# A change to a kernel

A Trainium2 kernel in Tile for eight cores. Each change is traced through the code before it is run; then its result is given, and at the end why.

## The reference

~~~python
import numpy as np
import jax
import jax.numpy as jnp
def _softmax(x, axis=-1):
    return jax.nn.softmax(x, axis=axis)
def _gelu(x):
    return jax.nn.gelu(x, approximate=True)
def _silu(x):
    return jax.nn.silu(x)
def _sigmoid(x):
    return jax.nn.sigmoid(x)
def _layernorm(x, axis=-1, eps=1e-05):
    m = jnp.mean(x, axis=axis, keepdims=True)
    v = jnp.var(x, axis=axis, keepdims=True)
    return (x - m) / jnp.sqrt(v + eps)
def _scatter_add(tgt, idx, src, axis=0):
    return tgt.at[idx].add(src)
def _segment_sum(src, seg, n):
    return jax.ops.segment_sum(src, seg, n)
kernel_name = 'mk_seq_postln_d1_jaxref_r8_d1ba2f'
def setup_float32(seed: int=0):
    np.random.seed(seed)
    _w = jnp.asarray
    def _L0_attn_setup():
        import jax, jax.numpy as jnp
        import numpy as np
        HIDDEN = 512
        NUM_HEADS = 32
        HEAD_DIM = HIDDEN // NUM_HEADS
        def _fp8_roundtrip(x):
            return x.astype(jnp.float8_e4m3fn).astype(jnp.float32)
        key = jax.random.key(0)
        ks = jax.random.split(key, 10)
        B, S = (2, 512)
        hidden_states = jax.random.normal(ks[0], (B, S, HIDDEN), dtype=jnp.float32)
        scale = 0.02
        def lin(kw, kb):
            w = jax.random.normal(kw, (HIDDEN, HIDDEN), dtype=jnp.float32) * scale
            b = jax.random.normal(kb, (HIDDEN,), dtype=jnp.float32) * scale
            return (w, b)
        wq, bq = lin(ks[1], ks[2])
        wk, bk = lin(ks[3], ks[4])
        wv, bv = lin(ks[5], ks[6])
        wl, bl = lin(ks[7], ks[8])
        wq, bq = (_fp8_roundtrip(wq), _fp8_roundtrip(bq))
        wk, bk = (_fp8_roundtrip(wk), _fp8_roundtrip(bk))
        wv, bv = (_fp8_roundtrip(wv), _fp8_roundtrip(bv))
        return {'hidden_states': hidden_states, 'wq': wq, 'bq': bq, 'wk': wk, 'bk': bk, 'wv': wv, 'bv': bv, 'wl': wl, 'bl': bl}
    _L0_attn_in = _L0_attn_setup()
    def _L0_ffn_setup():
        import jax, jax.numpy as jnp
        import numpy as np
        import math
        B, S, IN, OUT = (4, 256, 512, 512)
        E, R, K = (8, 64, 128)
        SCALE = 64.0 / 64.0
        MULTIPLIER = 1.0
        key = jax.random.key(0)
        ks = jax.random.split(key, 6)
        return {'x': jax.random.normal(ks[0], (B, S, IN), jnp.float32), 'W_org': jax.random.normal(ks[1], (OUT, IN), jnp.float32) * 0.02, 'lora_down': jax.random.normal(ks[2], (E, IN, R), jnp.float32) * 0.02, 'lora_up': jax.random.normal(ks[3], (E, R, OUT), jnp.float32) * 0.02, 'lora_keys': jax.random.normal(ks[4], (E, K), jnp.float32), 'Wq': jax.random.normal(ks[5], (K, IN), jnp.float32) * 0.02}
    _L0_ffn_in = _L0_ffn_setup()
    _d = {'L0_attn_hidden_states': _L0_attn_in['hidden_states'], 'L0_attn_wq': _L0_attn_in['wq'], 'L0_attn_bq': _L0_attn_in['bq'], 'L0_attn_wk': _L0_attn_in['wk'], 'L0_attn_bk': _L0_attn_in['bk'], 'L0_attn_wv': _L0_attn_in['wv'], 'L0_attn_bv': _L0_attn_in['bv'], 'L0_attn_wl': _L0_attn_in['wl'], 'L0_attn_bl': _L0_attn_in['bl'], 'L0_ffn_W_org': _L0_ffn_in['W_org'], 'L0_ffn_lora_down': _L0_ffn_in['lora_down'], 'L0_ffn_lora_up': _L0_ffn_in['lora_up'], 'L0_ffn_lora_keys': _L0_ffn_in['lora_keys'], 'L0_ffn_Wq': _L0_ffn_in['Wq']}
    _x0 = _d['L0_attn_hidden_states']
    _d['L0_attn_hidden_states'] = jax.random.normal(jax.random.fold_in(jax.random.key(0), 1), (4, 256, 512), dtype=_x0.dtype)
    del _x0
    return _d
def reference_float32(L0_attn_hidden_states, L0_attn_wq, L0_attn_bq, L0_attn_wk, L0_attn_bk, L0_attn_wv, L0_attn_bv, L0_attn_wl, L0_attn_bl, L0_ffn_W_org, L0_ffn_lora_down, L0_ffn_lora_up, L0_ffn_lora_keys, L0_ffn_Wq):
    def _L0_attn_ref(hidden_states, wq, bq, wk, bk, wv, bv, wl, bl):
        import jax, jax.numpy as jnp
        import numpy as np
        HIDDEN = 512
        NUM_HEADS = 32
        HEAD_DIM = HIDDEN // NUM_HEADS
        def _fp8_roundtrip(x):
            return x.astype(jnp.float8_e4m3fn).astype(jnp.float32)
        B, S, E = hidden_states.shape
        H, D = (NUM_HEADS, HEAD_DIM)
        q = (hidden_states @ wq.T + bq).reshape(B, S, H, D)
        k = (hidden_states @ wk.T + bk).reshape(B, S, H, D)
        v = (hidden_states @ wv.T + bv).reshape(B, S, H, D)
        latent = hidden_states @ wl.T + bl
        scores = jnp.einsum('bshd,bstd->bsht', q, k) / np.sqrt(D).astype(np.float32)
        probs = jax.nn.softmax(scores, axis=-1)
        context = jnp.einsum('bsht,bstd->bshd', probs, v).reshape(B, S, E)
        return context
    def _L0_ffn_ref(x, W_org, lora_down, lora_up, lora_keys, Wq):
        import jax, jax.numpy as jnp
        import numpy as np
        import math
        B, S, IN, OUT = (4, 256, 512, 512)
        E, R, K = (8, 64, 128)
        SCALE = 64.0 / 64.0
        MULTIPLIER = 1.0
        base = jnp.einsum('bsi,oi->bso', x, W_org)
        q = jnp.einsum('bi,ki->bk', x.mean(axis=1), Wq)
        scores = jnp.einsum('bk,ek->be', q, lora_keys) / math.sqrt(K)
        coeffs = jax.nn.softmax(scores, axis=-1)
        h = jnp.einsum('bsi,eir->bser', x, lora_down)
        delta = jnp.einsum('be,bser,ero->bso', coeffs, h, lora_up)
        return base + delta * (SCALE * MULTIPLIER)
    x = L0_attn_hidden_states
    x = _layernorm(x + _L0_attn_ref(x, L0_attn_wq, L0_attn_bq, L0_attn_wk, L0_attn_bk, L0_attn_wv, L0_attn_bv, L0_attn_wl, L0_attn_bl), axis=-1)
    x = _layernorm(x + _L0_ffn_ref(x, L0_ffn_W_org, L0_ffn_lora_down, L0_ffn_lora_up, L0_ffn_lora_keys, L0_ffn_Wq), axis=-1)
    return x
_drawn_inputs = setup_float32
def setup_float32(seed=0):
    import zlib
    import numpy as np
    out = dict(_drawn_inputs(seed))
    spreads = {}
    factors = {'L0_attn_wq': 3.133,
     'L0_attn_bq': 8.0,
     'L0_attn_wk': 2.825,
     'L0_attn_bk': 8.0,
     'L0_attn_bv': 8.0,
     'L0_ffn_lora_keys': 8.0,
     'L0_ffn_Wq': 8.0}
    for name, (base, spread) in spreads.items():
        noise = np.random.default_rng([zlib.crc32(name.encode()), seed]).standard_normal(out[name].shape)
        drawn = base * np.exp(spread * noise) if base else spread * noise
        out[name] = jnp.asarray(drawn.astype(out[name].dtype))
    for name, factor in factors.items():
        out[name] = (out[name] * factor).astype(out[name].dtype)
    return out
def setup_inputs():
    return {k: jnp.asarray(v).astype(jnp.bfloat16) for k, v in setup_float32(0).items()}
def reference(**inputs):
    out = reference_float32(**{k: v.astype(jnp.float32) for k, v in inputs.items()})
    return jax.tree.map(lambda v: v.astype(jnp.bfloat16), out)
~~~

## The kernel

This version passes the check below.

~~~python
from contextlib import ExitStack
import concourse.bass as bass
import concourse.tile as tile
from concourse import mybir
from concourse.libnrt import get_dma_mask_from_physical, logical_to_physical_core_id
from concourse.masks import make_identity
BF = mybir.dt.bfloat16
F32 = mybir.dt.float32
ACT = mybir.ActivationFunctionType
ALU = mybir.AluOpType
AX = mybir.AxisListType
ET = mybir.EngineType
MESH = ("core_a", "core_b")
EPS = 1e-5
def input_shard_spec():
    return {"L0_attn_hidden_states": (MESH, "hbm", None)}
def _route(arm, rank):
    node = arm.logical - arm.logical % 8 + rank
    phys = logical_to_physical_core_id(node)
    return phys % 8, arm.pa.rid, get_dma_mask_from_physical(arm.pa.phys, phys)
def kernel(tc: tile.TileContext, ins: dict, outs: list) -> None:
    nc = tc.nc
    x_d = ins["L0_attn_hidden_states"][:].flatten_outer_dims()
    w_d = [ins["L0_attn_w" + c][:].rearrange("(p c) i -> p c i", c=4) for c in "qkv"]
    wo_d = ins["L0_ffn_W_org"][:]
    down_d = ins["L0_ffn_lora_down"][:]
    up_d = ins["L0_ffn_lora_up"][:]
    keys_d = ins["L0_ffn_lora_keys"][:]
    fq_d = ins["L0_ffn_Wq"][:]
    out_d = outs[0][:].flatten_outer_dims()
    with tc.sbuf_pool(name="sb", bufs=1) as sb, tc.psum_pool(name="ps", bufs=1) as psp:
        keep = [psp.tile([128, 512], F32, name="bank%d" % b) for b in range(4)]
        early = tc.psum_pool(name="early", bufs=1)
        pool = early.__enter__()
        bank = [pool.tile([128, 512], F32, name="early%d" % b) for b in range(4)] + keep
        half = [b[:].bitcast(BF) for b in bank]
        recv = sb.tile([128, 8], F32, name="recv")
        gath = [sb.tile([128, 512], BF, name="gath%d" % r) for r in range(8)]
        mine = sb.tile([128, 512], BF, name="mine")
        coll = tc.collective(
            replica_groups=[list(range(8))],
            shared_outs=[recv[:]] + [g[:] for g in gath[1:]],
            sems=8,
        )
        order = tc.manual_schedule(engines={ET.PE, ET.Activation, ET.DVE, ET.SP})
        with order, ExitStack() as stack:
            x = sb.tile([128, 512], BF, name="x")
            w = [sb.tile([128, 4, 512], BF, name="w%d" % j) for j in range(3)]
            wz = sb.tile([128, 512], BF, name="wz")
            nc.vector.memset(wz[:], 0.0)
            bias = [sb.tile([128, 512], BF, name="bias%d" % j) for j in range(3)]
            for j in range(3):
                nc.vector.memset(bias[j][:], 0.0)
            ones = sb.tile([128, 128], BF, name="ones")
            nc.vector.memset(ones[:], 1.0)
            ident = sb.tile([128, 128], BF, name="ident")
            make_identity(nc, ident[:])
            nc.sync.dma_start(out=x[:], in_=x_d)
            for j, (c, queue) in enumerate(zip("qkv", (nc.sync, nc.sync, nc.gpsimd))):
                queue.dma_start(out=bias[j][0:1, :], in_=ins["L0_attn_b" + c][:].unsqueeze(0))
            fq = sb.tile([128, 512], BF, name="fq")
            keys = sb.tile([8, 128], BF, name="keys")
            wo = sb.tile([128, 4, 512], BF, name="wo")
            down = sb.tile([128, 8, 4, 64], BF, name="down")
            up = sb.tile([128, 4, 512], BF, name="up")
            for j in range(1, 3):
                for hf in range(2):
                    nc.sync.dma_start(
                        out=w[j][:, hf * 2 : hf * 2 + 2], in_=w_d[j][:, hf * 2 : hf * 2 + 2]
                    )
            nc.sync.dma_start(out=wo[:], in_=wo_d.rearrange("(c p) i -> p c i", p=128))
            nc.sync.dma_start(out=fq[:], in_=fq_d)
            nc.sync.dma_start(out=keys[:], in_=keys_d)
            nc.sync.dma_start(
                out=down[:].rearrange("p e c r -> p e (c r)"),
                in_=down_d.rearrange("e (p c) r -> p e (c r)", c=4),
            )
            nc.sync.dma_start(
                out=up[:],
                in_=up_d.rearrange("e r o -> (e r) o").rearrange("(c p) o -> p c o", p=128),
            )
            eps = sb.tile([128, 1], F32, name="eps")
            nc.vector.memset(eps[:], EPS)
            V = sb.tile([128, 32, 17], BF, name="V")
            nc.vector.memset(V[:, :, 16:17], 1.0)
            pmask = sb.tile([128, 2], F32, name="pmask")
            nc.vector.tensor_reduce(
                out=pmask[:],
                in_=ident[:].rearrange("p (a par d) -> p par a d", par=2, d=16),
                axis=AX.XY,
                op=ALU.add,
            )
            cc = stack.enter_context(coll)
            sem_x, sem_g = cc.sems[0], cc.sems
            for hf in range(2):
                nc.scalar.dma_start(
                    out=w[0][:, hf * 2 : hf * 2 + 2], in_=w_d[0][:, hf * 2 : hf * 2 + 2]
                )
            nc.scalar.preload_act_table_set("natural_log_exp_and_others")
            def vcopy(out, in_):
                nc.vector.tensor_copy(out=out, in_=in_)
            def acopy(out, in_):
                nc.scalar.copy(out=out, in_=in_)
            def busy(b, n):
                for _ in range(n):
                    nc.tensor.matmul(
                        bank[b][:], lhsT=wz[:, 0:128], rhs=wz[:], start=True, stop=True
                    )
            PS = {(0, 0): 4, (0, 1): 5, (1, 0): 6, (1, 1): 7, (2, 0): 0, (2, 1): 1}
            TB = {(0, 0): 0, (0, 1): 2, (1, 0): 0, (1, 1): 2, (2, 0): 0, (2, 1): 2}
            ps = {
                key: bank[b][:, 0:256].rearrange("p (c n) -> p c n", c=2) for key, b in PS.items()
            }
            def bias_mm(j, hf, start):
                nc.tensor.matmul(
                    ps[j, hf],
                    lhsT=ident[:, 0:1].to_broadcast([128, 128]),
                    rhs=bias[j][:].rearrange("p (q c) -> p c q", c=4)[:, hf * 2 : hf * 2 + 2],
                    start=start,
                    stop=not start,
                )
            busy(7, 3)
            xT = sb.tile([128, 4, 128], BF, name="xT")
            xTj = sb.tile([128, 4, 128], BF, name="xTj")
            hx = [half[b][:, 0:512].rearrange("p (c n) -> p c n", c=4) for b in range(8)]
            idj = ident[:].rearrange("p (tb j r) -> p j tb r", tb=4, j=4)
            for ic in range(4):
                nc.tensor.transpose(
                    hx[ic // 2][:, ic % 2, :], x[:, ic * 128 : (ic + 1) * 128], ident[:]
                )
            for ic in range(4):
                nc.tensor.transpose(hx[2][:, ic, :], x[:, ic * 128 : (ic + 1) * 128], idj)
            vcopy(xT[:, 0:2], hx[0][:, 0:2])
            acopy(xT[:, 2:4], hx[1][:, 0:2])
            vcopy(xTj[:], hx[2])
            wT = {}
            def trans_w(j, hf):
                for ic in range(4):
                    hb = half[TB[j, hf] + ic // 2].rearrange("p (i k m) -> p i k m", i=4, k=2)
                    for k in range(2):
                        nc.tensor.transpose(
                            hb[:, ic % 2, k, :],
                            w[j][:, hf * 2 + k, ic * 128 : (ic + 1) * 128],
                            ident[:],
                        )
                wT[j, hf] = sb.tile([128, 4, 2, 128], BF, name="wT%d%d" % (j, hf))
            def evac_w(j, hf, part):
                b = TB[j, hf] + part
                (vcopy, acopy)[part](
                    wT[j, hf][:, part * 2 : part * 2 + 2].rearrange("p i k m -> p (i k m)"),
                    half[b][:, 0:512],
                )
            hd = [sb.tile([128, 32, 16], BF, name="hd%d" % j) for j in range(2)]
            tm = {}
            def proj_mm(j, hf, first=False, last=True, ics=range(4)):
                for ic in ics:
                    nc.tensor.matmul(
                        ps[j, hf],
                        lhsT=(xTj if j == 2 else xT)[:, ic, :],
                        rhs=wT[j, hf][:, ic],
                        start=first and ic == 0,
                        stop=last and ic == 3,
                    )
            def proj_tm(j, hf, eng):
                tm[j, hf] = sb.tile([128, 2, 128], BF, name="tm%d%d" % (j, hf))
                eng(tm[j, hf][:], ps[j, hf])
            def proj_hd(j, hf):
                if j < 2:
                    out = hd[j][:, :, hf * 8 : hf * 8 + 8].rearrange("p t (c q) -> p c q t", c=2)
                else:
                    out = V[:, :, 0:16].rearrange("p t (q c) -> p c q t", c=4)
                    out = out[:, hf * 2 : hf * 2 + 2]
                nc.vector.transpose(out=out, in_=tm[j, hf][:].rearrange("p c (h q) -> p c q h", q=4))
            def dT(j, jj, b, k):
                nc.tensor.transpose(
                    hx[b][:, k, :],
                    hd[j][:, jj * 8 : jj * 8 + 8, :].rearrange("p t d -> p (t d)"),
                    ident[:],
                )
            trans_w(0, 0)
            evac_w(0, 0, 0)
            evac_w(0, 0, 1)
            trans_w(0, 1)
            evac_w(0, 1, 0)
            evac_w(0, 1, 1)
            trans_w(1, 0)
            evac_w(1, 0, 0)
            evac_w(1, 0, 1)
            bias_mm(0, 0, True)
            proj_mm(0, 0)
            proj_tm(0, 0, acopy)
            trans_w(1, 1)
            evac_w(1, 1, 0)
            evac_w(1, 1, 1)
            proj_hd(0, 0)
            bias_mm(0, 1, True)
            proj_mm(0, 1)
            proj_tm(0, 1, acopy)
            proj_hd(0, 1)
            bias_mm(1, 0, True)
            proj_mm(1, 0)
            proj_tm(1, 0, acopy)
            proj_hd(1, 0)
            bias_mm(1, 1, True)
            proj_mm(1, 1)
            proj_tm(1, 1, acopy)
            proj_hd(1, 1)
            qs = sb.tile([128, 4, 128], BF, name="qs")
            for jj in range(4):
                dT(0, jj, 4, jj)
            acopy(qs[:], hx[4])
            trans_w(2, 0)
            evac_w(2, 0, 0)
            for jj in range(4):
                dT(1, jj, 5 + jj // 3, jj % 3)
            trans_w(2, 1)
            ks = sb.tile([128, 4, 4, 2, 32], BF, name="ks")
            for e in range(2):
                nc.vector.tensor_scalar(
                    out=ks[:, 0:3, :, e, :],
                    in0=hx[5][:, 0:3].rearrange("p j (tb t) -> p j tb t", tb=4),
                    scalar1=pmask[:, e : e + 1],
                    scalar2=None,
                    op0=ALU.mult,
                )
                nc.scalar.activation(
                    ks[:, 3:4, :, e, :],
                    hx[6][:, 0:1].rearrange("p j (tb t) -> p j tb t", tb=4),
                    ACT.Copy,
                    scale=pmask[:, e : e + 1],
                )
            evac_w(2, 1, 0)
            evac_w(2, 0, 1)
            evac_w(2, 1, 1)
            S = [bank[4 + rg] for rg in range(4)]
            for rg in range(4):
                for j in range(4):
                    for tb in range(4):
                        nc.tensor.matmul(
                            S[rg][tb * 32 : tb * 32 + 32, 0:256].rearrange(
                                "p (e j t) -> p j e t", e=2, j=4
                            )[:, j],
                            lhsT=qs[rg * 32 : rg * 32 + 32, j, tb * 32 : tb * 32 + 32],
                            rhs=ks[rg * 32 : rg * 32 + 32, j, tb],
                            start=j == 0,
                            stop=False,
                            skip_group_check=True,
                        )
            nm = sb.tile([128, 4, 8], BF, name="nm")
            P = [sb.tile([128, 2, 128], BF, name="P%d" % rg) for rg in range(4)]
            PT = sb.tile([128, 4, 2, 128], BF, name="PT")
            def neg_max(rg):
                nc.vector.tensor_reduce(
                    out=nm[:, rg, :],
                    in_=S[rg][:, 0:256].rearrange("p (s t) -> p s t", t=32),
                    axis=AX.X,
                    op=ALU.max,
                    negate=True,
                )
            def sub_max(rg, act=True):
                nc.tensor.matmul(
                    S[rg][:, 0:256],
                    lhsT=ident[:],
                    rhs=nm[:, rg, :].unsqueeze(2).to_broadcast([128, 8, 32]),
                    start=False,
                    stop=True,
                    skip_group_check=True,
                )
                if act:
                    exp_p(rg)
            def exp_p(rg):
                nc.scalar.activation(
                    P[rg][:].rearrange("p b m -> p (b m)"), S[rg][:, 0:256], ACT.Exp, scale=0.25
                )
            def trans_p(rg):
                for e in range(2):
                    nc.tensor.transpose(hx[4 + rg][:, e, :], P[rg][:, e, :], ident[:])
            proj_mm(2, 0, first=True, last=False)
            bias_mm(2, 0, False)
            keysT = sb.tile([128, 2, 2, 4], BF, name="keysT")
            kps = bank[2][:, 0:16]
            for k in range(4):
                nc.tensor.matmul(
                    kps[:, k * 4 : k * 4 + 4],
                    lhsT=keys[:],
                    rhs=ident[0:8, (k // 2 + k) % 2 : 8 : 2],
                    start=True,
                    stop=True,
                )
            nc.scalar.activation(
                keysT[:].rearrange("p k m c -> p (k m c)"), kps, ACT.Copy,
                scale=128.0**-0.5 / 256.0,
            )
            proj_tm(2, 0, acopy)
            gps = bank[2][:, 64:128].rearrange("p (c e) -> p c e", c=4)
            gT = sb.tile([128, 4, 16], BF, name="gT")
            proj_mm(2, 1, first=True, last=False, ics=(0, 1))
            for c in range(4):
                nc.tensor.matmul(
                    gps[:, c, :],
                    lhsT=fq[:, c::4],
                    rhs=keysT[:].rearrange("p k m c -> p (k m c)"),
                    start=True,
                    stop=True,
                )
            acopy(gT[:], gps)
            neg_max(0)
            sub_max(0)
            neg_max(1)
            proj_mm(2, 1, first=False, last=False, ics=(2, 3))
            sub_max(1)
            bias_mm(2, 1, False)
            proj_tm(2, 1, acopy)
            for rg in range(2, 4):
                neg_max(rg)
                sub_max(rg)
                trans_p(rg - 2)
            proj_hd(2, 0)
            vcopy(PT[:, 0], hx[4][:, 0:2])
            proj_hd(2, 1)
            acopy(PT[:, 1], hx[5][:, 0:2])
            trans_p(2)
            vcopy(PT[:, 2], hx[6][:, 0:2])
            trans_p(3)
            acopy(PT[:, 3], hx[7][:, 0:2])
            early.__exit__(None, None, None)
            xv = x[:].rearrange("p (h d) -> p h d", d=16)
            dh = [slice(0, 8), slice(8, 16)]
            Y = [keep[2 + hf][:, 0:256].rearrange("p (h d) -> p h d", d=8) for hf in range(2)]
            def trans_wo(c, b):
                for oc in range(4):
                    nc.tensor.transpose(hx[b][:, oc, :], wo[:, oc, c::4], ident[:])
            def evac_wo(c, b):
                acopy(woT[:, c], half[b][:, 0:512])
            with tc.psum_pool(name="mid", bufs=1) as mid:
                O = mid.tile([128, 4, 512], F32, name="O")
                for rg in range(4):
                    for e in range(2):
                        for tb in range(4):
                            for j in range(4):
                                a = rg * 2 + e
                                nc.tensor.matmul(
                                    O[tb * 32 : tb * 32 + 32, j, a * 17 : a * 17 + 17],
                                    lhsT=PT[j * 32 : j * 32 + 32, rg, e, tb * 32 : tb * 32 + 32],
                                    rhs=V[j * 32 : j * 32 + 32, tb * 8 + a, :],
                                    start=True,
                                    stop=True,
                                )
                for hf in range(2):
                    nc.tensor.matmul(
                        Y[hf], lhsT=ident[:], rhs=xv[:, :, dh[hf]], start=True, stop=False
                    )
                woT = sb.tile([128, 4, 512], BF, name="woT")
                for c in range(2):
                    trans_wo(c, 4 + c)
                    evac_wo(c, 4 + c)
                rinv = sb.tile([128, 4, 8], F32, name="rinv")
                C = sb.tile([128, 4, 8, 16], BF, name="C")
                Ov = O[:, :, 0:136].rearrange("p j (a d) -> p j a d", d=17)
                nc.vector.reciprocal(rinv[:], Ov[:, :, :, 16])
                for hf in range(2):
                    ds = slice(hf * 8, hf * 8 + 8)
                    nc.vector.tensor_tensor(
                        out=C[:, :, :, ds],
                        in0=Ov[:, :, :, ds],
                        in1=rinv[:].unsqueeze(3).to_broadcast([128, 4, 8, 8]),
                        op=ALU.mult,
                    )
            ctx = sb.tile([128, 32, 16], BF, name="ctx")
            late = tc.psum_pool(name="late", bufs=1)
            pool = late.__enter__()
            bank = [pool.tile([128, 512], F32, name="late%d" % b) for b in range(4)] + keep
            half = [b[:].bitcast(BF) for b in bank]
            hx = [h[:, 0:512].rearrange("p (c n) -> p c n", c=4) for h in half]
            def busy2(b, n):
                for _ in range(n):
                    nc.tensor.matmul(
                        bank[b][:], lhsT=wz[:, 0:128], rhs=wz[:], start=True, stop=True
                    )
            st = sb.tile([128, 2, 6], F32, name="sta")
            ybf = sb.tile([128, 512], BF, name="ybf")
            Z = [bank[2 + hf][:, 0:256].rearrange("p (h d) -> p h d", d=8) for hf in range(2)]
            for hf in range(2):
                nc.tensor.matmul(
                    Z[hf], lhsT=ident[:], rhs=xv[:, :, dh[hf]], start=True, stop=False
                )
            for hf in range(2):
                ds = dh[hf]
                nc.vector.transpose(
                    out=ctx[:, :, ds].rearrange("p h d -> p d h"),
                    in_=C[:].rearrange("p j a d -> p d (j a)")[:, ds],
                )
                for t in (Y, Z):
                    nc.tensor.matmul(
                        t[hf], lhsT=ident[:], rhs=ctx[:, :, ds], start=False, stop=True
                    )
                acopy(ybf[:].rearrange("p (h d) -> p h d", d=16)[:, :, ds], Z[hf])
            trans_wo(2, 0)
            gsp = bank[3][:, 256:272]
            for c in range(4):
                nc.tensor.matmul(gsp, lhsT=ones[:], rhs=gT[:, c, :], start=c == 0, stop=c == 3)
            trans_wo(3, 1)
            gsum = sb.tile([128, 16], BF, name="gsum")
            for hf in range(2):
                nc.vector.bn_stats(out=st[:, hf, :], in_=keep[2 + hf][:, 0:256])
            mv = sb.tile([128, 2], F32, name="mva")
            nc.vector.bn_aggr(out=mv[:], in_=st[:])
            yc = sb.tile([128, 512], BF, name="yc")
            lv = sb.tile([128, 2], F32, name="lv")
            r = sb.tile([128, 1], BF, name="r")
            nrm = sb.tile([128, 1], BF, name="nrm")
            negm = sb.tile([128, 1], F32, name="negm")
            nc.scalar.activation(lv[:, 0:1], mv[:, 1:2], ACT.Ln, bias=eps[:])
            nc.scalar.activation(r[:], lv[:, 0:1], ACT.Exp, scale=-0.5)
            nc.vector.tensor_scalar(
                out=yc[:], in0=ybf[:], scalar1=mv[:, 0:1], scalar2=None, op0=ALU.subtract
            )
            nc.vector.tensor_scalar(
                out=negm[:], in0=mv[:, 0:1], scalar1=-1.0, scalar2=None, op0=ALU.mult
            )
            for q in range(2):
                vcopy(woT[:, 2, q * 256 : q * 256 + 256], half[0][:, q * 256 : q * 256 + 256])
            nc.scalar.activation(nrm[:], r[:], ACT.Copy, scale=negm[:])
            acopy(gsum[:], gsp)
            ycT = sb.tile([128, 4, 128], BF, name="ycT")
            for c in range(2):
                nc.tensor.transpose(hx[4][:, c, :], yc[:, c::4], ident[:])
            for c in range(4):
                nc.tensor.matmul(
                    bank[2][:, c : c + 1], lhsT=ybf[:, c::4], rhs=r[:], start=True, stop=True
                )
            for c in range(2, 4):
                nc.tensor.transpose(hx[5][:, c - 2, :], yc[:, c::4], ident[:])
            acopy(ycT[:, 0:2], hx[4][:, 0:2])
            yb = sb.tile([128, 4], BF, name="yb")
            vcopy(yb[:], bank[2][:, 0:4])
            for q in range(2):
                vcopy(woT[:, 3, q * 256 : q * 256 + 256], half[1][:, q * 256 : q * 256 + 256])
            acopy(ycT[:, 2:4], hx[5][:, 0:2])
            U = [bank[b][:, 0:256] for b in (6, 7)]
            os = [slice(0, 256), slice(256, 512)]
            for hf in range(2):
                nc.tensor.matmul(U[hf], lhsT=ident[:], rhs=yc[:, os[hf]], start=True, stop=False)
            sc = bank[3][:, 0:16]
            nc.tensor.matmul(
                sc, lhsT=nrm[:].to_broadcast([128, 128]), rhs=gsum[:], start=True, stop=False
            )
            for c in range(4):
                nc.tensor.matmul(
                    sc,
                    lhsT=yb[:, c : c + 1].to_broadcast([128, 128]),
                    rhs=gT[:, c, :],
                    start=False,
                    stop=c == 3,
                )
            part = sb.tile([128, 8], F32, name="part")
            vcopy(part[0:64, :], sc[0:64, 0:8])
            vcopy(part[64:128, :], sc[64:128, 8:16])
            n_x = None
            for arm in tc.SwitchCoreId([ET.Pool], n=128):
                pid, rid, mask = _route(arm, (arm.logical % 8) ^ 1)
                mask &= -mask
                n_x = bin(mask).count("1")
                cc.remote_dma(
                    recv[:], part[:], remote_sem=sem_x, pid=pid, routing_id=rid, dma_engine_mask=mask
                )
            cc.wait_inc(sem_x, n_x, acquire=[recv[:]])
            h = sb.tile([128, 512], BF, name="h")
            for hf, b in enumerate((0, 2)):
                for ic in range(4):
                    nc.tensor.matmul(
                        bank[b][:, 0:256].rearrange("p (e r) -> p e r", e=4),
                        lhsT=ycT[:, ic, :],
                        rhs=down[:, hf * 4 : hf * 4 + 4, ic, :],
                        start=ic == 0,
                        stop=ic == 3,
                    )
                (vcopy, acopy)[hf](h[:, hf * 256 : hf * 256 + 256], bank[b][:, 0:256])
            hb = [hx[(4, 5)[c % 2]][:, c // 2, :] for c in range(4)]
            def base_mm(ic):
                for hf in range(2):
                    nc.tensor.matmul(
                        U[hf], lhsT=ycT[:, ic, :], rhs=woT[:, ic, os[hf]], start=False, stop=False
                    )
            base_mm(0)
            for c in range(4):
                nc.tensor.transpose(hb[c], h[:, c * 128 : c * 128 + 128], ident[:])
                if c % 2:
                    base_mm(c // 2 + 1)
            base_mm(3)
            eps2 = sb.tile([128, 1], F32, name="eps2")
            nc.vector.tensor_scalar(
                out=eps2[:], in0=mv[:, 1:2], scalar1=EPS, scalar2=EPS, op0=ALU.add, op1=ALU.mult
            )
            tot = sb.tile([128, 8], F32, name="tot")
            gm = sb.tile([128, 1], F32, name="gm")
            nc.vector.tensor_tensor_reduce(
                out=tot[:], in0=part[:], in1=recv[:], scale=-1.0, scalar=3.0e38,
                op0=ALU.add, op1=ALU.min, accum_out=gm[:],
            )
            ge = sb.tile([128, 8], F32, name="ge")
            gs = sb.tile([128, 1], F32, name="gs")
            nc.scalar.activation(ge[:], tot[:], ACT.Exp, bias=gm[:], scale=-1.0, accum_out=gs[:])
            cf = sb.tile([128, 4], F32, name="cf")
            nc.vector.reciprocal(gs[:], gs[:])
            nc.scalar.activation(cf[:], ge[:, 0:4], ACT.Copy, scale=gs[:])
            hT = [sb.tile([128, 128], BF, name="hT%d" % c) for c in range(4)]
            for c in (0, 2):
                nc.vector.tensor_scalar(
                    out=hT[c][:],
                    in0=hb[c],
                    scalar1=ge[:, c : c + 1],
                    scalar2=gs[:],
                    op0=ALU.mult,
                    op1=ALU.mult,
                )
                nc.scalar.activation(
                    hT[c + 1][:], hb[c + 1], ACT.Copy, scale=cf[:, c + 1 : c + 2]
                )
            st2 = sb.tile([128, 2, 6], F32, name="stb")
            for c, hf in ((0, 0), (1, 0), (0, 1), (2, 0), (3, 0), (1, 1), (2, 1), (3, 1)):
                nc.tensor.matmul(
                    U[hf],
                    lhsT=hT[c][:],
                    rhs=up[:, c, hf * 256 : hf * 256 + 256],
                    start=False,
                    stop=c == 3,
                )
            ubf = sb.tile([128, 512], BF, name="ubf")
            for hf in range(2):
                nc.vector.bn_stats(out=st2[:, hf, :], in_=U[hf])
                acopy(ubf[:, os[hf]], U[hf])
            mv2 = sb.tile([128, 2], F32, name="mvb")
            nc.vector.bn_aggr(out=mv2[:], in_=st2[:])
            r2 = sb.tile([128, 1], F32, name="r2")
            nc.scalar.activation(lv[:, 1:2], mv2[:, 1:2], ACT.Ln, bias=eps2[:])
            nc.scalar.activation(r2[:], lv[:, 1:2], ACT.Exp, scale=-0.5)
            nc.vector.tensor_scalar(
                out=mine[:],
                in0=ubf[:],
                scalar1=mv2[:, 0:1],
                scalar2=r2[:],
                op0=ALU.subtract,
                op1=ALU.mult,
            )
            for arm in tc.SwitchCoreId([ET.Pool, ET.SP, ET.Activation], n=128):
                rk = arm.logical % 8
                if rk:
                    if rk % 2 == 0:
                        nc.gpsimd.tensor_copy(out=mine[0:1, 0:1], in_=mine[0:1, 0:1])
                    pid, rid, mask = _route(arm, 0)
                    cc.remote_dma(
                        gath[rk][:], mine[:], remote_sem=sem_g[rk], pid=pid, routing_id=rid,
                        dma_engine_mask=mask,
                    )
                else:
                    nc.sync.dma_start(out=out_d[0:128, :], in_=mine[:])
                    for k, s in enumerate((1, 3, 5, 4, 7, 2, 6)):
                        src = logical_to_physical_core_id(arm.logical + s)
                        n = bin(get_dma_mask_from_physical(src, arm.pa.phys)).count("1")
                        cc.wait_inc(sem_g[s], n, acquire=[gath[s][:]])
                        q = nc.scalar if k in (1, 3) else nc.sync
                        q.dma_start(out=out_d[s * 128 : (s + 1) * 128, :], in_=gath[s][:])
            late.__exit__(None, None, None)
~~~

## The check

Each version is built for the chip and then run in the instruction-level simulator with its race detector on. The run must end, and the outputs must be finite and agree with the reference within bounds. A version can fail by a data race, a semaphore race, a deadlock, NaN or inf, wrong values, a read of memory that it has not written, or a refusal by the build. The simulator fills memory that was never written with NaN and refuses most reads of bytes that still belong to an earlier tile. Tile gives a tile its slot at its first write; tiles of one tag take their slots in the order in which the code first writes them, while other ready work may be reordered; a deadlock over slots is found when the kernel is built.

## Change 1, to the kernel above

~~~diff
--- before.py
+++ after.py
@@ -213,6 +213,7 @@
             evac_w(2, 0, 0)
             for jj in range(4):
                 dT(1, jj, 5 + jj // 3, jj % 3)
+            evac_w(2, 0, 1)
             trans_w(2, 1)
             ks = sb.tile([128, 4, 4, 2, 32], BF, name="ks")
             for e in range(2):
@@ -230,8 +231,22 @@
                     scale=pmask[:, e : e + 1],
                 )
             evac_w(2, 1, 0)
-            evac_w(2, 0, 1)
             evac_w(2, 1, 1)
+            keysT = sb.tile([128, 2, 2, 4], BF, name="keysT")
+            kps = bank[7][:, 256:272]
+            for k in range(4):
+                nc.tensor.matmul(
+                    kps[:, k * 4 : k * 4 + 4],
+                    lhsT=keys[:],
+                    rhs=ident[0:8, (k // 2 + k) % 2 : 8 : 2],
+                    start=True,
+                    stop=True,
+                )
+            nc.scalar.activation(
+                keysT[:].rearrange("p k m c -> p (k m c)"), kps, ACT.Copy,
+                scale=128.0**-0.5 / 256.0,
+            )
+            proj_mm(2, 0, first=True, last=False)
             S = [bank[4 + rg] for rg in range(4)]
             for rg in range(4):
                 for j in range(4):
@@ -275,26 +290,10 @@
             def trans_p(rg):
                 for e in range(2):
                     nc.tensor.transpose(hx[4 + rg][:, e, :], P[rg][:, e, :], ident[:])
-            proj_mm(2, 0, first=True, last=False)
             bias_mm(2, 0, False)
-            keysT = sb.tile([128, 2, 2, 4], BF, name="keysT")
-            kps = bank[2][:, 0:16]
-            for k in range(4):
-                nc.tensor.matmul(
-                    kps[:, k * 4 : k * 4 + 4],
-                    lhsT=keys[:],
-                    rhs=ident[0:8, (k // 2 + k) % 2 : 8 : 2],
-                    start=True,
-                    stop=True,
-                )
-            nc.scalar.activation(
-                keysT[:].rearrange("p k m c -> p (k m c)"), kps, ACT.Copy,
-                scale=128.0**-0.5 / 256.0,
-            )
             proj_tm(2, 0, acopy)
-            gps = bank[2][:, 64:128].rearrange("p (c e) -> p c e", c=4)
+            gps = bank[7][:, 320:384].rearrange("p (c e) -> p c e", c=4)
             gT = sb.tile([128, 4, 16], BF, name="gT")
-            proj_mm(2, 1, first=True, last=False, ics=(0, 1))
             for c in range(4):
                 nc.tensor.matmul(
                     gps[:, c, :],
@@ -304,25 +303,28 @@
                     stop=True,
                 )
             acopy(gT[:], gps)
+            proj_mm(2, 1, first=True, last=False, ics=(0, 1))
             neg_max(0)
             sub_max(0)
+            proj_mm(2, 1, first=False, last=False, ics=(2, 3))
             neg_max(1)
-            proj_mm(2, 1, first=False, last=False, ics=(2, 3))
             sub_max(1)
             bias_mm(2, 1, False)
-            proj_tm(2, 1, acopy)
-            for rg in range(2, 4):
-                neg_max(rg)
-                sub_max(rg)
-                trans_p(rg - 2)
+            neg_max(2)
+            sub_max(2)
+            trans_p(0)
+            neg_max(3)
+            sub_max(3)
+            trans_p(1)
+            trans_p(2)
             proj_hd(2, 0)
-            vcopy(PT[:, 0], hx[4][:, 0:2])
+            proj_tm(2, 1, vcopy)
             proj_hd(2, 1)
+            acopy(PT[:, 0], hx[4][:, 0:2])
             acopy(PT[:, 1], hx[5][:, 0:2])
-            trans_p(2)
             vcopy(PT[:, 2], hx[6][:, 0:2])
             trans_p(3)
-            acopy(PT[:, 3], hx[7][:, 0:2])
+            vcopy(PT[:, 3], hx[7][:, 0:2])
             early.__exit__(None, None, None)
             xv = x[:].rearrange("p (h d) -> p h d", d=16)
             dh = [slice(0, 8), slice(8, 16)]
~~~

### Trace

1. The diff, hunk by hunk.
   - Hunk 1: `evac_w(2, 0, 1)` moves ahead of `trans_w(2, 1)`. It touches bank 1 and `wT[2,0]`.
   - Hunk 2: the old `evac_w(2, 0, 1)` goes. `keysT`, `kps` and its four matmuls move ahead of the score loop, with `kps = bank[7][:, 256:272]` instead of bank 2. `proj_mm(2, 0, first=True, last=False)` also moves ahead of the score loop (bank 0).
   - Hunk 3: the old copies of these go. `gps` becomes `bank[7][:, 320:384]` instead of bank 2. The first half of `proj_mm(2, 1)` leaves its place before the `gps` loop.
   - Hunk 4: that half now follows `acopy(gT[:], gps)`; the max/subtract/transpose sequence is unrolled. `proj_tm(2, 1)` goes to VectorE, `PT[:, 0]` to ScalarE and `PT[:, 3]` to VectorE; `trans_p(2)` comes earlier.

2. Hunk 1: does the earlier evacuation read finished data? `TB[2,0] = 0`, so part 1 is bank 1, which `trans_w(2, 0)` writes for ic = 2, 3. That call stands before. `trans_w(2, 1)` uses banks 2 and 3, so nothing overwrites bank 1 in between. Closed.

3. Hunk 2, early `proj_mm(2, 0)`: it writes `ps[2,0]`, bank 0 columns 0:256, and reads `wT[2,0]` and `xTj`. Parts 0 and 1 of `wT[2,0]` are both evacuated above it. Bank 0 was last read by `evac_w(2, 0, 0)`, and Tile orders that read before the write. Its group stays open until `bias_mm(2, 0, False)`; do matmuls between them touch bank 0? The score loop writes `bank[4 + rg]`, banks 4 to 7. None does, so the bias adds to an intact sum.

4. Hunk 2, `kps` in bank 7: `PS[1,1] = 7`, so bank 7 last held the k projection, read by `proj_tm(1, 1, acopy)` earlier. `dT(1, ...)` uses `5 + jj // 3`, banks 5 and 6 only. The four matmuls each have `start=True` on 4 columns of 256:272, complete in themselves. Clearing bits between them leaves data alone, and nothing accumulates in bank 7 yet. The ScalarE read follows. `keys` is loaded by `nc.sync.dma_start(out=keys[:], ...)`, and `keysT` is assigned before its uses. Closed.

5. Score loop on bank 7, rg = 3. For j = 0 and tb = 0..3 each matmul writes 32 partitions with `start=j == 0` true, so each clears its own quadrant of the bank. For j = 1, 2, 3, `start=False` meets clear bits on fresh columns and overwrites. After j = 3 all of columns 0:256 hold q·k scores and their bits are set. `stop=False`: the group is still open, because `sub_max(3)` must add `-max` with `start=False`.

6. Hunk 3, `gps` in bank 7. Program order on TensorE under `tc.manual_schedule(engines={ET.PE, ...})`: the score loop, `bias_mm(2, 0, False)`, then four `gps[:, c, :]` matmuls with `start=True, stop=True`, columns 320+16c to 336+16c, 128 partitions. Only much later comes `sub_max(3)`. Are the disjoint columns 320:384 versus 0:256 enough? The Trainium skill's PSUM page states that a first matmul clears the written-bits over the entire 2 KiB bank in every quadrant it writes, whichever columns it names, while leaving data. Output here spans M = 128 partitions (`lhsT=fq[:, c::4]`, 128 columns), hence all four quadrants. The first `gps` matmul therefore clears the bits of S[3] columns 0:256. The scores remain readable, but their bits are now clear.

7. Does anything set them again before `sub_max(3)`? Later `gps` matmuls set only columns 320:384. `proj_mm(2, 1)` and `bias_mm(2, 1)` write bank 1; `sub_max(0..2)` write banks 4, 5, 6; `trans_p(0)` writes bank 4. None writes bank 7 columns 0:256. VectorE's `neg_max(3)` only reads.

8. The consequence: `neg_max(3)` reads true scores and gives `nm[:, 3, :] = -max`. Then `sub_max(3)` issues `S[rg][:, 0:256]` with `start=False` onto clear bits, so it overwrites. S[3] becomes `-max`, broadcast over 32 columns, instead of `score - max`. `exp_p(3)` yields exp(-0.25·max), the same for all 32 t of each slot.

9. Does the result stay finite? P[3] is positive and uniform over t. The sum comes from the ones column of V, and `nc.vector.reciprocal(rinv[:], Ov[:, :, :, 16])` divides by 32 times that constant. The softmax for rg = 3 becomes a plain mean over the 32 heads, for slots a = 6, 7 of every tb: a quarter of the tokens. The reference weights q and k are scaled up by about 3, so the true softmax is not near uniform. The context of those rows differs by a large part of its own size, and the first layernorm carries that on. The magnitude is well beyond rounding.

10. Does the passing program confirm this clearing for bank 7? `proj_mm(1, 1)` left bits set on columns 0:256 there. Scores for j = 1..3 come out right only if the j = 0 start clears columns it does not write. So the bank-wide clear is already needed by the score loop itself.

11. Banks 4 to 6: no new start enters them between scores and `sub_max`, so rg = 0, 1, 2 stay right.

12. Hunk 4, remaining order. `proj_tm(2, 1, vcopy)` follows `bias_mm(2, 1, False)` and precedes `proj_hd(2, 1)`; VectorE and ScalarE may both read PSUM and write SBUF. `trans_p(2)` follows `sub_max(2)` with its exp. `trans_p(3)` writes bf16 columns 0:256 of bank 7, fp32 columns 0:128, after `exp_p(3)` has read. ScalarE order keysT, tm, gT, exp 0..3, PT 0, PT 1 waits only on TensorE work issued earlier; no cycle. `acopy(gT[:], gps)` and the neighbouring bank 7 accesses get Tile's bank-level ordering, so no collision.

13. Weighing: the only fault is the open S[3] group losing its bits to `gps`. It is fixed by TensorE program order, so it occurs on every schedule, and the PSUM page notes that such a mistake raises no error, only wrong numbers. A refusal by a group check is possible but less likely, since the S matmuls carry `skip_group_check=True`. The forecast is finite, wrong values.

Verdict before the run: it gives wrong values (chance of passing: 4 in 100).

### Result

The version gave wrong values.

~~~text
AssertionError: relative error 9.396166e-02 > 2e-2
assert 0.09396166014294964 < 0.02
~~~

## Trying a fix

Steps 6 to 8 found this fault: the `gps` starts in `bank[7]` clear the bits of `S[3]`, so `sub_max(3)` overwrites its scores, and the relative error of 9.396166e-02 exceeds 2e-2. `gps` needs a bank without an open group; bank 2, its former home, has none.

~~~diff
--- before.py
+++ after.py
@@ -293,5 +293,5 @@
             bias_mm(2, 0, False)
             proj_tm(2, 0, acopy)
-            gps = bank[7][:, 320:384].rearrange("p (c e) -> p c e", c=4)
+            gps = bank[2][:, 64:128].rearrange("p (c e) -> p c e", c=4)
             gT = sb.tile([128, 4, 16], BF, name="gT")
             for c in range(4):
~~~

Bank 7 then receives no start between the score loop and `sub_max(3)`, so `-max` is added to intact scores. Bank 2 was last read by `evac_w(2, 1, 0)`, which stands earlier, and `acopy(gT[:], gps)` reads it before `early` closes. `kps` may stay in bank 7, since its matmuls precede the scores. The open sums in banks 0 and 1 meet no foreign start. A second hidden fault is unlikely, because the failing run ended without a race report. Chance of passing: 95 in 100.

The patched version passed the check.

The run confirms that moving `gps` out of bank 7 brings the values within bounds; it was not run on a chip. The patch cures the fault and adds no order of its own. It gives up only the change's new bank for `gps`; `kps` stays in bank 7. The `gps` loop could instead stay in bank 7 if it moved ahead of the score loop, beside `keysT`; no run tested that.

## Why change 1 failed

The rule is the one that step 6 takes from the Trainium skill's PSUM page: a first matmul clears the written-bits by bank and quadrant, not by column. Before the change, `gps` and `kps` both lay in bank 2, where no group was open, so nothing cleared the bits of S[3] before `sub_max(3)`. A chip would give wrong numbers too: that page measured the rule on trn2.

The trace in hindsight. The forecast was right, by the true cause. Step 6 decided it, and steps 7 to 9 carried it to a finite, uniform P[3]. The recount agrees: 4 times 16 columns fill 320:384, four j of 64 columns fill 0:256, and 8 of each 32 tokens are hit. The result settles step 13's doubt about a group check. The patched version keeps the other moves of the change and passes, which agrees with steps 2 to 4 and 12.

To carry over. When a change moves a complete `start=True` matmul into a bank where another accumulation group is still open, compare bank and quadrants rather than columns, and look for a later `start=False` matmul that still needs the cleared bits.
